# A change to a kernel

A Trainium2 kernel in Tile. Each change is traced through the code before it is run; then its result is given, and at the end why.

## The inputs

From the reference program:

~~~python
kernel_name = 'mk_rec_standalone_d1_rec_5d73a8'
def setup_inputs(seed: int = 0):
    np.random.seed(seed)
    _w = jnp.asarray
    def _rec_inputs():
        import jax
        import jax.numpy as jnp
        _rk = jax.random.key(seed)
        r_feat = -0.000292821 + 1.00034 * jax.random.normal(jax.random.fold_in(_rk, 1), (16384, 256), jnp.float32)
        r_bids = jax.random.randint(jax.random.fold_in(_rk, 2), (16384,), 0, 8, jnp.int32)
        return r_feat, r_bids
    r_feat, r_bids = _rec_inputs()
    def _L0_rec_setup():
        import jax, jax.numpy as jnp
        import numpy as np
        B = 8
        LMAX = 3072
        IN_DIM = 256
        RED = 8
        EPS = 1e-05
        NEG = -1000000000.0
        key = jax.random.key(seed)
        ks = jax.random.split(key, 8)
        N = 16384
        d = IN_DIM
        dqk = d // RED
        feat = jax.random.normal(ks[0], (N, d), jnp.float32)
        bids = jnp.sort(jax.random.randint(ks[1], (N,), 0, B)).astype(jnp.int32)
        s = 1.0 / np.sqrt(d)
        Wq = jax.random.normal(ks[2], (d, dqk), jnp.float32) * s
        Wk = jax.random.normal(ks[3], (d, dqk), jnp.float32) * s
        Wv = jax.random.normal(ks[4], (d, d), jnp.float32) * s
        Wt = jax.random.normal(ks[5], (d, d), jnp.float32) * s
        gamma = jnp.ones((d,), jnp.float32)
        beta = jnp.zeros((d,), jnp.float32)
        return {'feat': feat, 'bids': bids, 'Wq': Wq, 'Wk': Wk, 'Wv': Wv, 'Wt': Wt, 'gamma': gamma, 'beta': beta}
    _L0_rec_all = _L0_rec_setup()
    _L0_rec_in = {k: v for k, v in _L0_rec_all.items() if k in ('Wq', 'Wk', 'Wv', 'Wt', 'gamma', 'beta', )}
    del _L0_rec_all
    return {
        "r_feat": r_feat,
        "r_bids": r_bids,
        "L0_rec_Wq": _L0_rec_in["Wq"],
        "L0_rec_Wk": _L0_rec_in["Wk"],
        "L0_rec_Wv": _L0_rec_in["Wv"],
        "L0_rec_Wt": _L0_rec_in["Wt"],
        "L0_rec_gamma": _L0_rec_in["gamma"],
        "L0_rec_beta": _L0_rec_in["beta"],
    }
~~~

## The kernel

This version passes the check below. Parts that the changes do not touch are left out, as marked.

~~~python
from contextlib import ExitStack
import concourse.bass as bass
import concourse.tile as tile
from concourse import mybir
from concourse.bass import ds, ts
from concourse.masks import make_identity
from concourse._compat import with_exitstack
F32 = mybir.dt.float32
I32 = mybir.dt.int32
BF16 = mybir.dt.bfloat16
F16 = mybir.dt.float16
AF = mybir.ActivationFunctionType
# ... lines 13 to 16 left out
P = 128
NB = 8
LMAX = 3072
# ... lines 20 to 24 left out
FT = 6
FW = FT * P
# ... lines 27 to 42 left out
):
    nc = tc.nc
    N, D = feat.shape
    DQ = wq.shape[1]
    J = N // P
    DH = D // P
# ... lines 49 to 55 left out
    ident = const.tile([P, P], F32, name="ident")
    make_identity(nc, ident)
    ones = const.tile([P, P], F32, name="ones")
# ... lines 59 to 66 left out
    with ExitStack() as att:
        keep = att.enter_context(tc.tile_pool(name="keep", bufs=1))
        n_bc = keep.tile([P, NB], F32, name="n_bc")
# ... lines 70 to 73 left out
        wvt = keep.tile([P, DH, D], F32, name="wvt")
        with ExitStack() as prep:
            pp = prep.enter_context(tc.tile_pool(name="prep", bufs=1))
            pps = prep.enter_context(tc.tile_pool(name="prep_ps", bufs=1, space=PSUM))
# ... lines 78 to 103 left out
            irow = pp.tile([P, P], F32, name="irow")
            iota_f(irow, [[1, P]], 0, 0, [P, P], "irow_i")
            pcol = pp.tile([P, 1], F32, name="pcol")
            iota_f(pcol, [[0, 1]], 0, 1, [P, 1], "pcol_i")
            ecol = pp.tile([P, NB], F32, name="ecol")
# ... lines 109 to 131 left out
            first = pp.tile([P, NB], F32, name="first")
# ... lines 133 to 135 left out
            less = pp.tile([NB, P], F32, name="less")
            hit = pp.tile([NB, P], F32, name="hit")
            mid = pp.tile([NB, 1], F32, name="mid")
            go = pp.tile([NB, 1], F32, name="go")
# ... lines 140 to 173 left out
            st_bc = pp.tile([P, NB], F32, name="st_bc")
# ... lines 175 to 178 left out
            def over_e(x):
                return x.unsqueeze(1).to_broadcast(S3)
            m3 = pp.tile(S3, F32, name="m3")
            w3 = pp.tile(S3, F32, name="w3")
            o3 = pp.tile(S3, F32, name="o3")
# ... lines 184 to 189 left out
            def tmp(name):
                return pp.tile([P, J], F32, name=name)
# ... lines 192 to 214 left out
            cbeg = pp.tile([P, NB], F32, name="cbeg")
# ... lines 216 to 252 left out
            edge = pp.tile([P, 2, NB], F32, name="edge")
# ... lines 254 to 283 left out
        seg = att.enter_context(tc.tile_pool(name="seg", bufs=1))
        work = att.enter_context(tc.tile_pool(name="work", bufs=2))
# ... lines 286 to 290 left out
        acc = seg.tile([P, CT, D], F32, name="acc")
        den = seg.tile([P, CT], F32, name="den")
        nmax = seg.tile([P, CT], F32, name="nmax")
        for b in range(NB):
# ... lines 295 to 314 left out
            with tc.tile_pool(name=f"psA{b}", bufs=2, space=PSUM) as psA:
# ... lines 316 to 325 left out
                    xT = work.tile([P, DH, CH], F32, tag="xT", name=f"xT{b}")
# ... lines 327 to 348 left out
            with tc.tile_pool(name=f"psB{b}", bufs=2, space=PSUM) as psB:
# ... lines 350 to 378 left out
                            po = psB.tile([P, D], F32, tag="po", name=f"po{b}")
# ... lines 380 to 400 left out
    GT = 8
    fin = ctx.enter_context(tc.tile_pool(name="fin", bufs=1))
    io = ctx.enter_context(tc.tile_pool(name="io", bufs=3))
    psF = ctx.enter_context(tc.tile_pool(name="psF", bufs=1, space=PSUM))
    tt = [fin.tile([P, GT, D], F32, name=f"tt{g}") for g in range(J // GT)]
# ... lines 406 to 435 left out
        sq = io.tile([P, GT, D], F32, tag="y", name=f"sq{g}")
# ... lines 437 to 441 left out
    nc.vector.tensor_mul(stat["scale"], stat["scale"], gamma_bc)
# ... lines 443 to 448 left out
        nc.vector.tensor_tensor(y, tt[g], over_tokens(stat["scale"]), ALU.mult)
# ... lines 450 to 452 left out
ENGINES = ("PE", "ACT", "DVE", "POOL", "SP")
# ... lines 454 to 459 left out
class Program:
    def __init__(self, nc):
# ... lines 462 to 472 left out
        self.loose, self.done = nc.alloc_semaphore("of_rows"), nc.alloc_semaphore("groups_done")
# ... lines 474 to 476 left out
    def box(self, ap):
        name = ap.tensor.name
        pat = [tuple(x) for x in ap.ap]
        if name not in self.where:
            lo = ap.offset
            hi = lo + sum((n - 1) * s for s, n in pat) + 1
            return name, 0, 1, lo, hi
        space, base, elem = self.where[name]
        pitch = 1
# ... lines 486 to 500 left out
    def op(self, eng, emit, reads=(), writes=(), dma=False, after=(), loose=False, quiet=False):
        o = Op()
        o.n = len(self.ops)
        o.eng, o.emit, o.dma, o.when = eng, emit, dma, self.when
# ... lines 505 to 537 left out
    def settle(self, o, deps):
        eng = o.eng
# ... lines 540 to 571 left out
        for d in sorted(dma_want, key=lambda x: -x.n):
            if not mask >> d.bit & 1:
                waits.append(d)
                mask |= 1 << d.bit
                clock, mask = self.merge((clock, mask), d.know)
        for e, (s, d) in sorted(want.items(), key=lambda x: -x[1][1].n):
            if clock.get(e, 0) < s:
                waits.append(d)
# ... lines 580 to 596 left out
    def register(self, eng, e, ap, hi, lo=0):
        def emit(x):
            self.regs[(eng, e)] = x.value_load(ap, min_val=lo, max_val=hi)
        self.op(eng, emit, [ap], [], quiet=True)
# ... lines 601 to 603 left out
        self.op(eng, emit, quiet=True)
    def values_of_waits(self):
# ... lines 606 to 626 left out
        done, at = set(), {e: 0 for e in ENGINES}
        moved = True
        while moved:
            moved = False
            for e, ops in order.items():
                while at[e] < len(ops) and all(d.carrier in done for d in ops[at[e]].waits):
# ... lines 633 to 635 left out
        for e, ops in order.items():
            assert at[e] == len(ops), (e, at[e], len(ops), [(d.eng, d.n) for d in ops[at[e]].waits])
        return order
    def run(self):
        nc = self.nc
        order = self.values_of_waits()
        sems = {e: nc.alloc_semaphore(f"at_{e}") for e in ENGINES}
# ... lines 643 to 661 left out
        def stream(eng):
            ops = order[eng]
            def go(e):
                k = 0
                while k < len(ops):
                    o = ops[k]
                    if o.when is None:
                        emit(e, o)
                        k += 1
                        continue
                    end = k
                    while end < len(ops) and ops[end].when == o.when:
                        end += 1
                    with e.If(self.regs[(eng, o.when[0])] > o.when[1]):
                        for x in ops[k:end]:
                            emit(e, x)
                    k = end
# ... lines 679 to 688 left out
        self.pg, self.when = pg, when
    def __enter__(self):
        self.old, self.pg.when = self.pg.when, self.when
    def __exit__(self, *_):
        self.pg.when = self.old
class Fast(Program):
    def given(self, e, k):
        return _Given(self, (e, k))
    def mm(self, out, lhsT, rhs, start=True, stop=True):
        return self.op(
            "PE", lambda e: e.matmul(out, lhsT, rhs, start=start, stop=stop, skip_group_check=True),
            [lhsT, rhs], [out],
        )
    def tr(self, out, in_, ident):
        return self.op("PE", lambda e: e.transpose(out, in_, ident), [in_, ident], [out])
    def act(self, out, in_, func, bias=0.0, scale=1.0):
        more = [x for x in (bias, scale) if not isinstance(x, (int, float))]
        return self.op(
            "ACT", lambda e: e.activation(out, in_, func, bias=bias, scale=scale), [in_, *more], [out]
        )
    def copy(self, eng, out, in_):
        if eng == "ACT":
            return self.op("ACT", lambda e: e.copy(out, in_), [in_], [out])
        return self.op(eng, lambda e: e.tensor_copy(out, in_), [in_], [out])
    def tt(self, out, a, b, op, eng="DVE"):
        return self.op(eng, lambda e: e.tensor_tensor(out, a, b, op), [a, b], [out])
    def ts(self, out, a, s1, op0, s2=None, op1=ALU.bypass, accum=None, eng="DVE"):
        more = [x for x in (s1, s2) if x is not None and not isinstance(x, (int, float))]
        outs = [out] if accum is None else [out, accum]
        return self.op(
            eng,
            lambda e: e.tensor_scalar(out, a, s1, s2, op0, op1, accum_out=accum)
            if accum is not None
            else e.tensor_scalar(out, a, s1, s2, op0, op1),
            [a, *more], outs,
        )
    def stt(self, out, a, s, b, op0, op1, accum=None):
        more = [s] if not isinstance(s, (int, float)) else []
        outs = [out] if accum is None else [out, accum]
        return self.op(
            "DVE",
            lambda e: e.scalar_tensor_tensor(out, a, s, b, op0, op1, accum_out=accum)
            if accum is not None
            else e.scalar_tensor_tensor(out, a, s, b, op0, op1),
            [a, b, *more], outs,
        )
    def red(self, out, in_, op=ALU.add):
        return self.op("DVE", lambda e: e.tensor_reduce(out, in_, AX.X, op), [in_], [out])
    def scan(self, out, a, b):
        return self.op(
            "DVE", lambda e: e.tensor_tensor_scan(out, a, b, 0.0, ALU.mult, ALU.add), [a, b], [out]
        )
    def recip(self, out, in_):
        return self.op("DVE", lambda e: e.reciprocal(out, in_), [in_], [out])
    def tr32(self, out, in_):
        return self.op("DVE", lambda e: e.transpose(out, in_), [in_], [out])
    def set(self, eng, out, value):
        return self.op(eng, lambda e: e.memset(out, value), [], [out])
    def iota(self, out, pattern, mult):
        return self.op(
            "POOL",
            lambda e: e.iota(
                out, pattern=pattern, base=0, channel_multiplier=mult, allow_small_or_imprecise_dtypes=True
            ),
            [], [out],
        )
    def dma(self, queue, out, in_, after=()):
        return self.op(queue, lambda e: e.dma_start(out, in_), [in_], [out], dma=True, after=after)
    def gather(self, out, table, ind, n, track=True):
        return self.op(
            "POOL",
            lambda e: e.indirect_dma_start(
                out=out, out_offset=None, in_=table,
                in_offset=bass.IndirectOffsetOnAxis(ap=ind, axis=0), bounds_check=n - 1, oob_is_err=False,
            ),
            [ind, table] if track else [ind], [out], dma=True,
        )
# ... lines 766 to 774 left out
def fast_path(nc, feat, bids, wq, wk, wv, wt, gamma, beta, out, bad):
    N, D = feat.shape
    DQ = wq.shape[1]
    J = N // P
    DH = D // P
    assert J == P and N == P * J and DH == 2 and DQ == 32
    GT = 8
    NG = J // GT
    NL = NB + 1
    TT = NB * FT
    QA, QB = 4 * P, 2 * P
    pg = Fast(nc)
    room = ExitStack()
    start = nc._sbuf_addr_for_side("left")
    start += -start % 64
    end = start
    plan = []
    def at(name, shape, dtype, off):
        h = nc.alloc_sbuf_tensor_at(name, shape, dtype, offset=off)
        pg.place(h, "SB", off, mybir.dt.size(dtype))
        return h
    def new(name, shape, dtype=F32):
        nonlocal end
        size = mybir.dt.size(dtype)
        for d in shape[1:]:
            size *= d
        plan.append((name, shape, dtype, end))
        h = at(name, shape, dtype, end)
        end += size + -size % 32
        return h
# ... lines 805 to 814 stand in the diff
    q[0], k[0] = new("q0", [P, FT * P]), new("k0", [P, 2, P])
    pa[0] = new("pa0", [P, FT, QA])
    vs[0] = new("vs0", [P, FT, D + 1])
    xT = new("xT", [P, DH, FT * P])
    w4, wvt = new("w4", [P, DH, P]), new("wvt", [P, DH, D])
    junk = [new("junk0", [P, P]), new("junk1", [P, P])]
    q[1], k[1] = new("q1", [P, FT * P]), new("k1", [P, 2, P])
    pa[1] = new("pa1", [P, FT, QA])
    vs[1] = new("vs1", [P, FT, D + 1])
    pb = new("pb", [P, FT, QB])
    sq = [new(f"sq{i}", [P, D]) for i in range(4)]
    NF = 9
    fb = [at(f"f{i}", [P, GT, D], F32, addr(lm) + 8192 * i) for i in range(NF)]
    assert end >= addr(lm) + 8192 * NF
    ident, ones, irow = new("ident", [P, P]), new("ones", [P, P]), new("irow", [P, P])
    ones_n = new("ones_n", [P, P])
    acc = new("acc", [P, 2, D])
    by_reads = new("by_reads", [P, 3, P])
    ecat = new("ecat", [P, 2, D])
# ... lines 834 to 838 left out
    ye = at("ye", [P, D], F32, addr(acc) + 1024)
    yh = at("yh", [P, D], BF16, addr(acc))
# ... lines 841 to 854 stand in the diff
    eps_t, spot, spot2 = new("eps_t", [P, 1]), new("spot", [P, 1]), new("spot2", [P, 1])
    armf, arm = new("armf", [1, NB]), new("arm", [1, 2 * NB], I32)
# ... lines 857 to 863 left out
    odd, over = new("odd", [P, 1]), new("over", [P, NL])
    good = new("good", [P, TT])
# ... lines 866 to 873 stand in the diff
    def tmp(name, shape, dtype=F32):
        nonlocal tmp_at
        size = mybir.dt.size(dtype)
        for d in shape[1:]:
            size *= d
        h = at(name, shape, dtype, tmp_at)
        tmp_at += size + -size % 32
        assert tmp_at <= tmp_end
        return h
    wv_sb, wt_sb, wvT = tmp("wv_sb", [P, DH, D]), tmp("wt_sb", [P, DH, D]), tmp("wvT", [P, DH, D])
    zt = tmp("zt", [P, D])
    b_i, bs_i = (tmp(x, [P, J], I32) for x in ("b_i", "bs_i"))
    tri, onesb, sm, sa, sc_ = (
# ... lines 887 to 911 stand in the diff
        pg.place(h, f"PS{i}", 0, 4)
        bank.append(h)
    ps_s, ps_o, ps_m = bank[0:4], bank[4:6], bank[6:8]
    turn = [0]
    def nb():
        turn[0] += 1
        return ps_m[turn[0] % 2]
    ORDER = (0, 1, 2, 3, 4, 5, 6, 15, 14, 13, 12, 7, 8, 9, 10, 11)
    t_rows = nc.dram_tensor("t_rows", [NB * FW, D], F32, kind="Internal").ap()
    row_of = nc.dram_tensor("row_of", [N, 1], I32, kind="Internal").ap()
# ... lines 922 to 924 left out
    def over_e(x, n=NB):
        return x.unsqueeze(1).to_broadcast([P, n, J])
# ... lines 927 to 932 left out
    pg.dma("SP", w4[:, :, 3 * DQ : 4 * DQ], wk.rearrange("(h p) m -> p h m", p=P))
    pg.dma("ACT", wv_sb[:], wv.rearrange("(h p) m -> p h m", p=P))
# ... lines 935 to 945 stand in the diff
    pg.set("DVE", one_b[:], 1.0)
# ... lines 947 to 963 stand in the diff
        for b in bank[h]:
            pg.copy(
                "ACT", b[:].rearrange("p (n c) -> p n c", n=4), ones[:].unsqueeze(1).to_broadcast([P, 4, P])
# ... lines 967 to 978 stand in the diff
    pg.set("POOL", ones_n[:], 1.0 / N)
    pg.set("POOL", rdens[:], 1.0)
# ... lines 981 to 989 left out
    def prefix(lo, hi, ps=None):
        n = hi - lo
        ps = ps or nb()
        last = lm[:, lo:hi, J - 1 : J].rearrange("p e x -> p (e x)")
# ... lines 994 to 1005 stand in the diff
        def last_():
            up = min(hi, NB)
# ... lines 1008 to 1020 stand in the diff
            pg.ts(reads_r[:, at_ : at_ + T], rcol[:, 0:T], n_bc[:, e : e + 1], ALU.is_lt)
# ... lines 1022 to 1048 stand in the diff
        return finish
    def present(e, t):
# ... lines 1051 to 1070 left out
        lo, n = c * QA, (QA if c == 0 else QB)
# ... lines 1072 to 1127 left out
    def attend(e, u):
        po = ps_o[u % 2]
# ... lines 1130 to 1136 left out
    def attended(e, u):
        po = ps_o[u % 2]
        m = e * FT + u
        last = e == NB - 1
        with present(e, u if last else 0):
            pg.recip(rdens[:, m : m + 1], po[:, D : D + 1])
        if last and u >= 4:
            pg.set("DVE", spot2[:], 0.0)
        with present(e, u if last else 0):
            pg.act(tk[:, m, :], po[:, 0:D], AF.Identity, scale=rdens[:, m : m + 1])
            if last:
                pg.act(sq[m % 4][:], po[:, 0:D], AF.Square, scale=rdens[:, m : m + 1])
        if last and u >= 4:
            pg.copy("ACT", spot[:], ones[:, 0:1])
        if u in (3, 5):
            lo, n = (0, 4) if u == 3 else (4, 2)
            r = e * FW + lo * P
# ... lines 1154 to 1156 left out
            )
    def mark(po):
        pg.mm(po[:, 510:511], ident[:], ones[:, 0:1])
    def square(e, u):
        m = e * FT + u
        pg.act(sq[m % 4][:], tk[:, m, :], AF.Square)
# ... lines 1163 to 1190 stand in the diff
            pg.tr(b[:, h * P : (h + 1) * P], wv_sb[:, h, m * P : (m + 1) * P], ident[:])
        pg.copy("ACT", wvT[:, m, :], b[:, 0:D])
    def wv_wt(h):
        b = bank[2 + h]
        for m in range(DH):
            pg.mm(b[:, 0:D], wvT[:, m, h * P : (h + 1) * P], wt_sb[:, m, :], start=(m == 0), stop=(m == 1))
        pg.copy("ACT", wvt[:, h, :], b[:, 0:D])
# ... lines 1198 to 1217 stand in the diff
        pg.stt(own1[:], tok[:], st_hi[:, e : e + 1], own1[:], ALU.is_lt, ALU.mult)
        pg.stt(lose[:], tok[:], st_bc[:, e : e + 1], same[:], ALU.is_lt, ALU.mult)
        pg.tt(lose[:], lose[:], own1[:], ALU.mult)
        pg.tt(own1[:], own1[:], lose[:], ALU.subtract)
        pg.scan(lm[:, e, 0:J], ones[:], own1[:])
    bx = [bank[0], bank[1]]
# ... lines 1224 to 1252 stand in the diff
    for eng in ("PE", "ACT", "DVE"):
        pg.register(eng, 0, tiles_i[0:1, 0:1], 2)
    project(0, 0)
# ... lines 1256 to 1267 stand in the diff
    for i, g in enumerate(ORDER):
        pg.set("POOL", turn_of[:, g : g + 1], float(i + 1))
# ... lines 1270 to 1274 left out
    values(0, 2)
    mark(ps_o[0])
# ... lines 1277 to 1282 stand in the diff
    list_tests(2, FT, 1)
    last_()
    pg.tr32(gb[:].rearrange("p s i -> p (s i)"), graw[:].rearrange("p s i -> p (s i)"))
    work = []
# ... lines 1287 to 1290 left out
    def everyone():
# ... lines 1292 to 1298 left out
        def d():
            pg.ts(below[:], pos[:], -float(LMAX), ALU.is_lt)
            pg.ts(above[:], pos[:], float(LMAX), ALU.is_ge)
            pg.ts(neg[:], pos[:], 0.0, ALU.is_lt)
            pg.tt(lose[:], neg[:], below[:], ALU.subtract)
# ... lines 1304 to 1312 stand in the diff
        def g():
            for go in prefix(4, NL, ps_s[3]):
# ... lines 1315 to 1331 left out
            pg.copy("DVE", armf[:], tiles_i[:])
# ... lines 1333 to 1338 left out
    def tables():
        def a():
            pg.ts(frow[:], ecol[:], float(FW), ALU.mult)
# ... lines 1342 to 1396 stand in the diff
            pg.stt(at1[:], at1[:], float(NB), above[:], ALU.add, ALU.mult)
            pg.stt(
# ... lines 1399 to 1402 left out
        def i():
            ed = edge[:].rearrange("p s e -> p (s e)").unsqueeze(1).to_broadcast([P, NB, 2 * NB])
            for u in range(FT):
                pg.ts(
# ... lines 1407 to 1414 stand in the diff
            pg.gather(ridl[:, t : t + 1], row_of, idxo[:, t : t + 1], N)
        for t in range(LT):
# ... lines 1417 to 1431 left out
    def one_hot():
        C = NG // 2
        def part(c):
            def go():
                x = eb[c % 2]
                for r in range(2):
                    pg.dma(
                        "SP", x[64 * r : 64 * r + 6 * NB, :],
                        edge_of[ORDER[2 * c + r] * GT * P : (ORDER[2 * c + r] + 1) * GT * P].unsqueeze(0).to_broadcast(
                            [6 * NB, GT * P]
                        ),
                    )
            def end():
# ... lines 1445 to 1450 stand in the diff
        todo = [ps[0][0]]
        for c in range(C):
# ... lines 1453 to 1458 left out
    def group_in(i, after=()):
# ... lines 1460 to 1464 left out
    lag, ready = [], []
    steps = {0: (1, 2, 3, 4, 5), 1: (0, 1, 2, 4, 5), 2: (0, 2, 3, 5), 3: (0, 1, 2, 3, 5)}
# ... lines 1467 to 1472 stand in the diff
        list_tests(3, FT)
    todo = everyone()
    work.extend([*todo[0:2], third, *todo[2:]])
    for e in range(NB - 1):
        n = e + 1
# ... lines 1478 to 1488 stand in the diff
                first = list_half(ahead, 0, ps_s[2])
            if e == 4 and u == 2:
# ... lines 1491 to 1493 left out
            attend(e, u)
            if ahead < NB and u == 0:
# ... lines 1496 to 1502 stand in the diff
            if e == 5 and 1 <= u < 1 + LT:
# ... lines 1504 to 1556 left out
                    pg.register("POOL", e_, tiles_i[0:1, e_ : e_ + 1], 2)
    slot(99)
    e = NB - 1
    b_e, sums = ps_m
# ... lines 1561 to 1568 left out
    for u in range(4):
# ... lines 1570 to 1591 left out
        if u == 1:
# ... lines 1593 to 1599 stand in the diff
    group_in(6)
# ... lines 1601 to 1607 left out
    for u in (4, 5, 3):
        m = e * FT + u
        with present(e, u):
            pg.mm(sums[:, 0:D], by_reads[:, u - 3, :], tk[:, m, :], start=False, stop=(u == 3))
            pg.mm(sums[:, D : 2 * D], by_reads[:, u - 3, :], sq[m % 4][:], start=False, stop=(u == 3))
    choose_rows(3)
    for i in range(7, NF):
        group_in(i)
    for t in range(LT):
# ... lines 1617 to 1631 left out
    scale, shift = ss[:, 0:D], ss[:, D : 2 * D]
# ... lines 1633 to 1702 left out
    for e in range(NB):
        pg.op("POOL", lambda x, e=e: (x.wait_ge(done, 1), x.wait_ge(done, pg.regs[("POOL", ("g", e))])), [], [])
# ... lines 1705 to 1710 left out
    for eng in ENGINES:
# ... lines 1712 to 1714 left out
    pg.op("POOL", lambda x: (x.wait_ge(done, 1), x.wait_ge(done, pg.regs[("POOL", "lastg")])), [], [])
# ... lines 1716 to 1721 left out
    first, last = min(s.num for s in held), max(s.num for s in held)
    assert (pg.loose.num, pg.done.num) == (first, first + 1)
    nc.gpsimd.sem_clear(range(first + 2, last + 1))
    nc.gpsimd.wait_ge(pg.loose, pg.regs[("POOL", "writes")])
    nc.gpsimd.sem_inc(pg.done, 1)
    nc.gpsimd.dma_reset(range(first, last + 1))
    nc.gpsimd.sem_clear(range(first, first + 2))
# ... lines 1729 to 1731 left out
def whole(nc, feat, bids, wq, wk, wv, wt, gamma, beta, out):
    with nc.sbuf_tensor("bad", [P, 1], I32) as bad:
        regs, marks = fast_path(nc, feat, bids, wq, wk, wv, wt, gamma, beta, out, bad)
        engines = {"PE": nc.tensor, "ACT": nc.scalar, "DVE": nc.vector, "POOL": nc.gpsimd, "SP": nc.sync}
        for name, eng in engines.items():
# ... lines 1737 to 1754 left out
def kernel(**inputs):
# ... lines 1756 to 1760 left out
    for name in _INS:
        a = np.ascontiguousarray(inputs[name])
        arrays[f"in_{name}"] = a
        args.append(
            nc.dram_tensor(f"in_{name}", a.shape, mybir.dt.from_np(a.dtype), kind="ExternalInput").ap()
        )
    for i, (shape, dtype) in enumerate(_OUTS):
        dt = mybir.dt.from_np(np.dtype(dtype))
        args.append(nc.dram_tensor(f"out_{i}", shape, dt, kind="ExternalOutput").ap())
# ... lines 1770 to 1772 left out
~~~

## The check

Each version is built for the chip and then run in the instruction-level simulator with its race detector on. The run must end, and the outputs must be finite and agree with the reference within bounds. A version can fail by a data race, a semaphore race, a deadlock, NaN or inf, wrong values, a read of memory that it has not written, or a refusal by the build. The simulator fills memory that was never written with NaN and refuses most reads of bytes that still belong to an earlier tile. Tile gives a tile its slot at its first write; tiles of one tag take their slots in the order in which the code first writes them, while other ready work may be reordered; a deadlock over slots is found when the kernel is built. The race detector takes semaphore waits and drains, with what follows from them, as order. Queue order serves between TensorE's matmuls and transposes, except in the row-tile case below; on another engine it does not order a compute instruction's write after an earlier compute instruction's read, whatever the distance. It also counts as data races, when nothing orders them, two engines on one PSUM bank and 32-partition quadrant, reads included; two matmuls from different row tiles of one tiling mode into one bank and quadrant; and two Pool instructions in which different Q7 cores both read or both write the same 16 partitions, the cores being counted from each operand's start partition. A wait on an engine's compute instruction covers its earlier compute instructions. Most reads of SBUF or PSUM bytes last written under another tensor's name are refused, padding included.

## Change 1, to the kernel above

~~~diff
--- before.py
+++ after.py
@@ -805,10 +805,10 @@
     def addr(h):
         return pg.where[h.name][1]
     xs = new("xs", [P, TT, D])
+    hot = new("hot", [P, NG // 2, GT, P], BF16)
     tk = new("tk", [P, TT, D])
-    hot = new("hot", [P, NG // 2, GT, P], BF16)
     pa, vs, q, k = [None] * 2, [None] * 2, [None] * 2, [None] * 2
-    lm = new("lm", [P, NL, J + 3], BF16)
+    lm, dl = new("lm", [P, NL, J], BF16), new("dl", [P, 2, J + 2], BF16)
     ge = new("ge", [P, 2, FT * P], BF16)
     it16 = new("it16", [P, FT * P], F16)
     pos, below, above = new("pos", [P, J]), new("below", [P, J]), new("above", [P, J])
@@ -841,14 +841,18 @@
     y3 = at("y3", [P, D], BF16, addr(acc) + 512)
     pcol, pm, emod = new("pcol", [P, 1]), new("pm", [P, 1]), new("emod", [P, 1])
     ecol, rcol = new("ecol", [P, NB]), new("rcol", [P, FT])
-    cbeg, cend, n_bc = new("cbeg", [P, NL]), new("cend", [P, NL]), new("n_bc", [P, NL])
+    cbeg, n_bc = new("cbeg", [P, NL]), new("n_bc", [P, NL])
     n_1 = new("n_1", [P, NL])
     later = new("later", [P, 2])
     rsq, cnt7, e7, ew = new("rsq", [P, D]), new("cnt7", [P, 2]), new("e7", [P, 2]), new("ew", [P, 2, FT])
+    hc, wc, s7 = new("hc", [P, NG // 2]), new("wc", [P, 1]), new("s7", [P, 2])
+    e8, eof, off, first_p = new("e8", [P, 1]), new("eof", [P, 2]), new("off", [P, 1]), new("first_p", [P, 1])
+    crow, cown, cidx = new("crow", [32, 1], I32), new("cown", [32, 1]), new("cidx", [32, 1], I32)
+    cdiag = new("cdiag", [32, 2 * NB])
     mask, idx = new("mask", [P, TT]), new("idx", [P, TT + LT], I32)
     reads_r, rdens = new("reads_r", [P, TT]), new("rdens", [P, TT])
     jd = new("jd", [P, 2 * FT])
-    jc, lr, pad = new("jc", [P, FT]), new("lr", [P, FT]), new("pad", [P, FT])
+    jc = new("jc", [P, FT])
     xsum, negx, cqk, rc = new("xsum", [P, 2]), new("negx", [P, 2]), new("cqk", [P, 1]), new("rc", [P, 1])
     rid_f, one_b = new("rid_f", [P, 2, LT]), new("one_b", [P, 1], BF16)
     eidx, ridl, idxo = new("eidx", [P, 1], I32), new("ridl", [P, LT], I32), new("idxo", [P, LT], I32)
@@ -866,8 +870,7 @@
     zrow, gbase, frow = new("zrow", [P, NB]), new("gbase", [P, NB]), new("frow", [P, NB])
     edge = new("edge", [P, 2, NB])
     pick, ecf = new("pick", [P, 2 * NB]), new("ecf", [P, 1])
-    both = new("both", [P, 2, 2, NB])
-    we = new("we", [2 * NB, P])
+    we = new("we", [P, P])
     cnt_f, turn_of = new("cnt_f", [P, NL]), new("turn_of", [1, NG])
     tmp_at = addr(tk) + (3 * FT - 2) * D * 4
     tmp_end = addr(tk) + TT * D * 4
@@ -887,25 +890,28 @@
         tmp("tri", [P, P], BF16), tmp("onesb", [P, P], BF16), tmp("sm", [P, P]), tmp("sa", [P, P]),
         tmp("sc", [P, P]),
     )
+    dif, shf = tmp("dif", [P, P], BF16), tmp("shf", [P, P], BF16)
     bs_f, own0, own1, neg = (tmp(x, [P, J]) for x in ("bs_f", "own0", "own1", "neg"))
     nwi, wfl = tmp("nwi", [P, 2], I32), tmp("wfl", [P, 2])
     less, hit1, hit2, popc, stv, lowp = (
         tmp(x, [P, NB]) for x in ("less", "hit1", "hit2", "popc", "stv", "lowp")
     )
     graw = tmp("graw", [P, 2, 32])
-    o3 = tmp("o3", [P, NB, J])
-    m3, w3 = tmp("m3", [P, NB, J]), tmp("w3", [P, NB, J])
+    o3 = tmp("o3", [P, NB, J], BF16)
+    m3, w3 = tmp("m3", [P, NB, J], BF16), tmp("w3", [P, NB, J])
+    own_b = tmp("own_b", [P, J], BF16)
     b_f, tok, same, own = (tmp(x, [P, J]) for x in ("b_f", "tok", "same", "own"))
     lose, row = (tmp(x, [P, J]) for x in ("lose", "row"))
     pci = tmp("pci", [P, 1], I32)
     st_bc, st_lo, st_hi = (tmp(x, [P, NB]) for x in ("st_bc", "st_lo", "st_hi"))
-    at1, at2, row1 = tmp("at1", [P, J]), tmp("at2", [P, J]), tmp("row1", [P, J])
+    at1, at2 = tmp("at1", [P, J]), tmp("at2", [P, J])
     at_h = tmp("at_h", [P, J], BF16)
     row_i = tmp("row_i", [P, J], I32)
     g16, gcmp = tmp("g16", [1, NG]), tmp("gcmp", [1, NB, NG])
     gcmp2 = at("gcmp2", [1, NB, NG], F32, addr(row))
     grp, parts_i = tmp("grp", [1, NB]), tmp("parts_i", [P, 1], I32)
-    room.enter_context(nc.sbuf_tensor("arena", [P, (end - start + 127) // 4], F32))
+    pitch = (end - start + 127) // 4
+    arena = room.enter_context(nc.sbuf_tensor("arena", [P, (end - start + 127) // 4], F32))
     bank = []
     for i in range(8):
         h = room.enter_context(nc.psum_tensor(f"ps{i}", [P, 512], F32))
@@ -935,11 +941,11 @@
     pg.dma("ACT", wt_sb[:], wt.rearrange("(h p) m -> p h m", p=P))
     pg.iota(irow[:], [[1, P]], 0)
     pg.iota(pcol[:], [[0, 1]], 1)
+    pg.set("POOL", zt[:], 0.0)
     pg.iota(pci[:], [[0, 1]], 1)
     pg.iota(ecol[:], [[1, NB]], 0)
-    pg.set("POOL", zt[:], 0.0)
+    pg.iota(it16[:], [[1, FT * P]], 0)
     pg.iota(rcol[:], [[P, FT]], 1)
-    pg.iota(it16[:], [[1, FT * P]], 0)
     pg.iota(tok[:], [[1, J]], J)
     pg.set("DVE", ones[:], 1.0)
     pg.set("DVE", onesb[:], 1.0)
@@ -947,17 +953,14 @@
     pg.set("DVE", bs_i[96:P, :], -1)
     pg.ts(tri[:], irow[:], pcol[:], ALU.is_gt)
     pg.ts(pm[:], pcol[:], float(PS), ALU.is_lt)
-    pg.copy("DVE", lm[:, :, J + 2 : J + 3], pcol[:].unsqueeze(1).to_broadcast([P, NL, 1]))
+    pg.ts(shf[:], irow[:], pcol[:], ALU.subtract, 1.0, ALU.is_equal)
+    pg.stt(dif[:], irow[:], pcol[:], shf[:], ALU.is_equal, ALU.subtract)
+    pg.ts(dl[:, :, J : J + 1], pcol[:].unsqueeze(1).to_broadcast([P, 2, 1]), 0.0, ALU.is_gt, float(J), ALU.mult)
     pg.ts(nwi[:, 0:1], pci[:], -1, ALU.mult)
     pg.tt(nwi[:, 0:1], nwi[:, 0:1], pci[:], ALU.bitwise_and)
     pg.copy("DVE", wfl[:, 0:1], nwi[:, 0:1])
     pg.tt(wfl[:, 1:2], pcol[:], wfl[:, 0:1], ALU.subtract)
     pg.tt(wfl[:, 0:1], pcol[:], wfl[:, 0:1], ALU.add)
-    pg.ts(sa[:], irow[:], pcol[:], ALU.is_ge)
-    pg.stt(sm[:], irow[:], wfl[:, 0:1], sa[:], ALU.is_lt, ALU.mult)
-    pg.ts(sc_[:], irow[:], wfl[:, 1:2], ALU.is_ge)
-    pg.tt(sm[:], sm[:], sc_[:], ALU.subtract)
-    pg.tt(sm[:], sm[:], sa[:], ALU.add)
     for eng in ENGINES:
         pg.leave(eng)
     def blank(h):
@@ -967,12 +970,8 @@
             )
     def zero_rows(e):
         pg.copy("ACT", xs[:, e * FT : (e + 1) * FT, :], zt[:].unsqueeze(1).to_broadcast([P, FT, D]))
+    zero_rows(0)
     blank(slice(4, 6))
-    zero_rows(0)
-    blank(slice(0, 4))
-    for g in (1, 2):
-        pg.copy("ACT", w4[:, :, g * DQ : (g + 1) * DQ], w4[:, :, 0:DQ])
-    zero_rows(1)
     pg.dma("SP", bs_i[0 : P - PS, :], bids2[PS:P, :])
     pg.set("POOL", reads_r[:], 0.0)
     pg.set("POOL", eps_t[:], EPS)
@@ -994,12 +993,7 @@
         pg.mm(ps[:, 0:n], tri[:], last)
         pg.mm(ps[:, n : 2 * n], onesb[:], last)
         def first():
-            head = lm[:, lo:hi, J : J + 1].rearrange("p e x -> p (e x)")
-            rest = lm[:, lo:hi, J + 1 : J + 2].rearrange("p e x -> p (e x)")
             pg.copy("DVE", cbeg[:, lo:hi], ps[:, 0:n])
-            pg.copy("DVE", head, cbeg[:, lo:hi])
-            pg.tt(cend[:, lo:hi], cbeg[:, lo:hi], last, ALU.add)
-            pg.tt(rest, cbeg[:, lo:hi], head, ALU.subtract)
         def then():
             pg.copy("DVE", n_bc[:, lo:hi], ps[:, n : 2 * n])
             pg.ts(n_1[:, lo:hi], ps[:, n : 2 * n], 1.0, ALU.max)
@@ -1008,13 +1002,16 @@
             pg.ts(armf[:, lo:up], n_bc[0:1, lo:up], 4.0 * P, ALU.is_ge)
             pg.stt(tiles_i[:, lo:up], n_bc[0:1, lo:up], 5.0 * P, armf[:, lo:up], ALU.is_ge, ALU.add)
         return first, then, last_
+    def spread(e, ps=None, eng="ACT"):
+        b = (ps or nb())[:, QB : QB + J]
+        pg.mm(b, dif[:], lm[:, e, :], start=True, stop=False)
+        pg.mm(b, shf[:], lm[:, e, J - 1 : J].to_broadcast([P, J]), start=False, stop=True)
+        pg.copy(eng, dl[:, e % 2, 0:J], b)
     def list_tests(e, T, part=None):
         if part != 1:
-            pg.ts(ge[:, 0, 0 : T * P], it16[:, 0 : T * P], cbeg[:, e : e + 1], ALU.is_ge)
-            pg.ts(ge[:, 1, 0 : T * P], it16[:, 0 : T * P], cend[:, e : e + 1], ALU.is_ge, -1.0, ALU.mult)
+            pg.ts(ge[:, e % 2, 0 : T * P], it16[:, 0 : T * P], cbeg[:, e : e + 1], ALU.is_ge)
         if part == 0:
             return
-        pg.ts(pad[:, 0:T], rcol[:, 0:T], n_bc[:, e : e + 1], ALU.is_ge, float(N), ALU.mult)
         if e < NB:
             at_ = e * FT
             pg.ts(mask[:, at_ : at_ + T], rcol[:, 0:T], n_1[:, e : e + 1], ALU.is_ge, NEG, ALU.mult)
@@ -1022,27 +1019,21 @@
     came = {}
     def list_half(e, h, ps):
         at_ = e * FT
-        s3 = slice(3 * h, 3 * h + 3)
-        pc = ps[:, 0 : 3 * (J + 3)].rearrange("p (t x) -> p t x", t=3)
+        pc = ps[:, 0 : 3 * (J + 1)].rearrange("p (t x) -> p t x", t=3)
         for t in range(3):
-            for s in range(2):
-                pg.mm(
-                    pc[:, t, :], ge[:, s, (3 * h + t) * P : (3 * h + t + 1) * P], lm[:, e, :],
-                    start=(s == 0), stop=(s == 1),
-                )
-        def col(c):
-            return pc[:, :, J + c : J + c + 1].rearrange("p t x -> p (t x)")
+            c = 3 * h + t
+            pg.mm(pc[:, t, :], ge[:, e % 2, c * P : (c + 1) * P], dl[:, e % 2, 0 : J + 1])
         def finish():
-            pg.tt(lr[:, s3], rcol[:, s3], col(0), ALU.subtract)
-            pg.tt(lr[:, s3], lr[:, s3], col(1), ALU.subtract)
             for t in range(3):
                 c = 3 * h + t
                 pg.ts(
-                    junk[t % 2][:], pc[:, t, 0:J], lr[:, c : c + 1], ALU.is_le, None, ALU.add,
+                    junk[t % 2][:], pc[:, t, 0:J], rcol[:, c : c + 1], ALU.is_le, None, ALU.add,
                     accum=jc[:, c : c + 1],
                 )
-            pg.tt(jc[:, s3], jc[:, s3], pad[:, s3], ALU.add)
-            pg.stt(idx[:, at_ + 3 * h : at_ + 3 * h + 3], col(2), float(J), jc[:, s3], ALU.mult, ALU.add)
+            pg.tt(
+                idx[:, at_ + 3 * h : at_ + 3 * h + 3], pc[:, :, J : J + 1].rearrange("p t x -> p (t x)"),
+                jc[:, 3 * h : 3 * h + 3], ALU.add,
+            )
             for t in range(3 * h, 3 * h + 3):
                 if e < NB:
                     came[e] = pg.gather(xs[:, at_ + t, :], feat, idx[:, at_ + t : at_ + t + 1], N, track=False)
@@ -1163,28 +1154,44 @@
     def moments(e, u):
         m = e * FT + u
         one = reads_r[:, m : m + 1]
-        pg.stt(acc[:, 0, :], tk[:, m, :], one, acc[:, 0, :], ALU.mult, ALU.add)
-        pg.stt(acc[:, 1, :], sq[m % 4][:], one, acc[:, 1, :], ALU.mult, ALU.add)
+        far = (addr(sq[m % 4]) - addr(tk)) // 4 - m * D
+        at_ = tk[:, m, :]
+        two = bass.AP(arena, (addr(tk) - start) // 4 + m * D, [[pitch, P], [far, 2], [1, D]])
+        pg.op(
+            "DVE",
+            lambda e: e.scalar_tensor_tensor(acc[:], two, one, acc[:], ALU.mult, ALU.add),
+            [at_, sq[m % 4][:], one, acc[:]], [acc[:]],
+        )
     cast_bids()
     pg.ts(own0[:], b_f[:], 0.0, ALU.is_equal, pm[:], ALU.mult)
     pg.scan(lm[:, 0, 0:J], ones[:], own0[:])
     first, then, last_ = prefix(0, 1)
+    spread(0)
+    for g in (1, 2):
+        pg.copy("ACT", w4[:, :, g * DQ : (g + 1) * DQ], w4[:, :, 0:DQ])
+    zero_rows(1)
     pg.ts(less[:], ecol[:], b_f[:, 0:1], ALU.is_gt)
+    pg.ts(sa[:], irow[:], pcol[:], ALU.is_ge)
+    first()
+    list_tests(0, FT, 0)
+    h0 = list_half(0, 0, ps_s[2])
+    pg.stt(sm[:], irow[:], wfl[:, 0:1], sa[:], ALU.is_lt, ALU.mult)
+    pg.ts(sc_[:], irow[:], wfl[:, 1:2], ALU.is_ge)
+    h0()
+    h1 = list_half(0, 1, ps_s[3])
+    pg.tt(sm[:], sm[:], sc_[:], ALU.subtract)
+    pg.tt(sm[:], sm[:], sa[:], ALU.add)
     sA, sB = ps_o
     pg.mm(sA[:, 0:NB], sm[:], less[:])
     pg.mm(sB[:, 256:257], sm[:], ones[:, 0:1])
-    first()
-    list_tests(0, FT, 0)
-    h0 = list_half(0, 0, nb())
     then()
+    pg.ts(ident[:], irow[:], pcol[:], ALU.is_equal)
     pg.ts(popc[:, 0:1], sB[:, 256:257], 7.0, ALU.add, 0.5, ALU.mult)
     pg.ts(hit1[:], sA[:, 0:NB], popc[:, 0:1], ALU.is_equal)
     pg.mm(sB[:, 0:NB], b_f[:], hit1[:])
-    h1 = list_half(0, 1, nb())
+    h1()
+    pg.tt(less[:], sB[:, 0:NB], ecol[:], ALU.is_lt)
     list_tests(0, FT, 1)
-    h0()
-    pg.tt(less[:], sB[:, 0:NB], ecol[:], ALU.is_lt)
-    pg.ts(ident[:], irow[:], pcol[:], ALU.is_equal)
     def wv_turned(m):
         b = bank[m]
         for h in range(DH):
@@ -1198,20 +1205,19 @@
     pg.mm(sA[:, 0:NB], sm[:], less[:])
     wv_turned(0)
     wv_turned(1)
-    h1()
     pg.ts(hit2[:], sA[:, 0:NB], popc[:, 0:1], ALU.is_equal)
     pg.ts(lowp[:], less[:], pcol[:], ALU.add)
     pg.tt(lowp[:], lowp[:], hit2[:], ALU.mult)
     pg.ts(stv[:], hit1[:], pcol[:], ALU.mult, float(J), ALU.mult)
     pg.tt(stv[:], stv[:], lowp[:], ALU.add)
-    wv_wt(0)
     pg.mm(sB[:, 0:NB], ones[:], stv[:])
     pg.copy("DVE", bs_f[:], bs_i[:])
     pg.tt(same[:], bs_f[:], b_f[:], ALU.is_equal)
     pg.copy("DVE", st_bc[:], sB[:, 0:NB])
     pg.ts(st_lo[:], st_bc[:], -float(LMAX), ALU.add)
     pg.ts(st_hi[:], st_bc[:], float(LMAX), ALU.add)
-    zero_rows(2)
+    pg.ts(rc[:], n_bc[:, 0:1], float(P), ALU.min, 1.0, ALU.max)
+    pg.recip(rc[:], rc[:])
     def owners(e):
         pg.ts(own1[:], b_f[:], float(e), ALU.is_equal)
         pg.stt(own1[:], tok[:], st_lo[:, e : e + 1], own1[:], ALU.is_ge, ALU.mult)
@@ -1224,29 +1230,29 @@
     def turned(t):
         for h in range(DH):
             pg.tr(bx[h][:, t * P : (t + 1) * P], xs[:, t, h * P : (h + 1) * P], ident[:])
-    last_()
-    owners(1)
     turned(0)
     for h in range(DH):
         pg.red(xsum[:, h : h + 1], bx[h][:, 0:P])
+    pg.ts(negx[:], xsum[:], rc[:], ALU.mult, -1.0, ALU.mult)
+    wv_wt(0)
+    turned(1)
+    for h in range(DH):
+        pg.mm(sA[:, 0:1], w4[:, h, :], negx[:, h : h + 1], start=(h == 0), stop=(h == 1))
+    last_()
+    owners(1)
+    turned(2)
     wv_wt(1)
-    turned(1)
     first, then, last_ = prefix(1, 2)
-    pg.ts(rc[:], n_bc[:, 0:1], float(P), ALU.min, 1.0, ALU.max)
-    pg.recip(rc[:], rc[:])
-    pg.ts(negx[:], xsum[:], rc[:], ALU.mult, -1.0, ALU.mult)
+    spread(1, ps_s[3])
+    pg.ts(cqk[:], sA[:, 0:1], -1.0, ALU.mult)
     first()
     list_tests(1, FT, 0)
-    turned(2)
-    for h in range(DH):
-        pg.mm(sA[:, 0:1], w4[:, h, :], negx[:, h : h + 1], start=(h == 0), stop=(h == 1))
     for h in range(DH):
         into_xT(h, 0, QB, bx[h][:, 0:QB])
     h0, h1 = list_half(1, 0, ps_s[2]), list_half(1, 1, ps_s[3])
     turned(3)
     then()
     list_tests(1, FT, 1)
-    pg.ts(cqk[:], sA[:, 0:1], -1.0, ALU.mult)
     for h in range(DH):
         into_xT(h, QB, QA, bx[h][:, QB:QA])
     h0()
@@ -1256,12 +1262,13 @@
     xt_rest(0)
     h1()
     last_()
-    for e in range(3, NB):
+    for e in range(2, NB):
         pg.dma("SP", xs[:, e * FT : (e + 1) * FT, :], zt[:].unsqueeze(1).to_broadcast([P, FT, D]), [came[1]])
     pg.set("POOL", acc[:], 0.0)
     pg.set("POOL", xl[:], 0.0)
     pg.set("POOL", tl[:], 0.0)
     pg.set("POOL", ridl[:], NB * FW)
+    pg.set("POOL", crow[:], 30000)
     pg.set("POOL", ecat[:], 0.0)
     for x in eb:
         pg.set("POOL", x[:], 99.0)
@@ -1277,6 +1284,7 @@
     pg.copy("ACT", spot[:], ones[:, 0:1])
     owners(2)
     first, then, last_ = prefix(2, 3)
+    spread(2)
     first()
     list_tests(2, FT, 0)
     then()
@@ -1304,9 +1312,9 @@
             pg.tt(lose[:], lose[:], same[:], ALU.mult)
             pg.tt(own[:], below[:], above[:], ALU.add)
             pg.tt(own[:], own[:], lose[:], ALU.add)
-            pg.ts(own[:], own[:], -1.0, ALU.mult, 1.0, ALU.add)
+            pg.ts(own_b[:], own[:], -1.0, ALU.mult, 1.0, ALU.add)
         def f():
-            pg.tt(o3[:], m3[:], over_e(own[:]), ALU.mult)
+            pg.tt(o3[:], m3[:], over_e(own_b[:]), ALU.mult)
             for e in range(4, NB):
                 pg.scan(lm[:, e, 0:J], ones[:], o3[:, e, :])
             pg.scan(lm[:, NB, 0:J], ones[:], lose[:])
@@ -1342,55 +1350,65 @@
             pg.stt(gbase[:], frow[:], 1.0, cbeg[:, 0:NB], ALU.subtract, ALU.add)
             pg.tt(w3[:], lm[:, 0:NB, 0:J], over_j(gbase[:]), ALU.add)
         def b():
-            pg.tt(o3[:], m3[:], over_e(own[:]), ALU.mult)
             pg.tt(w3[:], w3[:], o3[:], ALU.mult)
         def c():
             by_token(row[:], w3[:])
-            pg.copy("DVE", row_i[:], row[:])
+            pg.ts(at1[:], own[:], 30000.0, ALU.mult)
+            pg.tt(row_i[:], row[:], at1[:], ALU.add)
             pg.dma("SP", row_of.rearrange("(p j) x -> p (j x)", j=J), row_i[:])
-            pg.ts(row1[:], row[:], 1.0, ALU.add)
-            pg.tt(row1[:], row1[:], own[:], ALU.mult)
-        def side_row(side, a_, c_):
-            def go():
-                pg.ts(at1[:], pos[:], float(a_), ALU.is_equal)
-                pg.stt(at2[:], pos[:], float(c_), at1[:], ALU.is_equal, ALU.add)
-                pg.tt(at2[:], at2[:], row1[:], ALU.mult)
-                pg.tt(w3[:], m3[:], over_e(at2[:]), ALU.mult)
-                pg.red(both[:, 0, side, :], w3[:])
-            return go
-        def side_count(side, off):
-            def go():
-                pg.tt(w3[:], m3[:], over_e(off), ALU.mult)
-                pg.red(both[:, 1, side, :], w3[:])
-            return go
+        def near():
+            pg.ts(parts_i[:], pci[:], NB - 1, ALU.bitwise_and)
+            pg.copy("DVE", e8[:], parts_i[:])
+            pg.ts(parts_i[:], pci[:], NB, ALU.bitwise_and)
+            pg.ts(off[:], parts_i[:], (LMAX - 1) / NB, ALU.mult)
+            pg.ts(parts_i[:], pci[:], 2 * NB, ALU.bitwise_and)
+            pg.stt(off[:], parts_i[:], -float(LMAX) / (2 * NB), off[:], ALU.mult, ALU.add)
+            pg.stt(
+                pick[:, 0:NB], irow[:, 0:NB], e8[:], st_bc[:], ALU.is_equal, ALU.mult, accum=first_p[:]
+            )
+            pg.tt(off[:], off[:], first_p[:], ALU.add)
+            pg.ts(first_p[:], off[:], 0.0, ALU.is_lt, 4.0 * N, ALU.mult)
+            pg.tt(cidx[:], off[0:32, :], first_p[0:32, :], ALU.add)
+            pg.ts(eof[:, 0:1], e8[:], float(FW), ALU.mult)
+            pg.ts(eof[:, 1:2], e8[:], float(FW), ALU.mult, float(FW), ALU.add)
+            pg.ts(parts_i[:], pci[:], 2 * NB - 1, ALU.bitwise_and)
+            pg.copy("DVE", emod[:], parts_i[:])
+            pg.ts(parts_i[:], pci[:], 6 * NB, ALU.bitwise_and)
+            pg.ts(later[:, 0:1], parts_i[:], float(2 * NB), ALU.is_ge)
+            pg.ts(later[:, 1:2], parts_i[:], float(4 * NB), ALU.is_ge)
+            pg.gather(crow[:], row_of, cidx[:], N)
         def g():
+            pg.ts(cown[:], crow[:], eof[0:32, 0:1], ALU.is_ge)
+            pg.stt(cown[:], crow[:], eof[0:32, 1:2], cown[:], ALU.is_lt, ALU.mult)
+            pg.stt(cown[:], crow[:], 1.0, cown[:], ALU.add, ALU.mult)
+            pg.ts(cdiag[:], irow[0:32, 0 : 2 * NB], emod[0:32, :], ALU.is_equal, cown[:], ALU.mult)
             ps = ps_s[3]
-            pg.mm(ps[:, 0 : 2 * NB], ones[:], both[:, 0, :, :].rearrange("p s e -> p (s e)"))
-            pg.mm(ps[0 : 2 * NB, 256 : 256 + P], both[:, 1, :, :].rearrange("p s e -> p (s e)"), ones[:])
-            pg.mm(ps[:, 32:34], ones[:], both[:, 1, :, NB - 1])
+            pg.mm(ps[:, 0 : 2 * NB], ones[0:32, :], cdiag[:])
             e_ps = ps[:, 0 : 2 * NB].rearrange("p (s e) -> p s e", s=2)
             pg.ts(edge[:], e_ps, 0.0, ALU.is_equal)
             pg.stt(zrow[:], frow[:], 1.0, n_bc[:, 0:NB], ALU.add, ALU.add)
             for side in range(2):
                 pg.tt(edge[:, side, :], edge[:, side, :], zrow[:], ALU.mult)
             pg.tt(edge[:], edge[:], e_ps, ALU.add)
-            pg.ts(we[:], ps[0 : 2 * NB, 256 : 256 + P], 1.0 / N, ALU.mult)
-            pg.ts(parts_i[:], pci[:], 2 * NB - 1, ALU.bitwise_and)
-            pg.copy("DVE", emod[:], parts_i[:])
-            pg.ts(parts_i[:], pci[:], 6 * NB, ALU.bitwise_and)
-            pg.ts(later[:, 0:1], parts_i[:], float(2 * NB), ALU.is_ge)
-            pg.ts(later[:, 1:2], parts_i[:], float(4 * NB), ALU.is_ge)
-            pg.copy("DVE", cnt7[:], ps[:, 32:34])
-            pg.ts(e7[:], edge[:, :, NB - 1], float((NB - 1) * FW + 1), ALU.subtract)
-            for side in range(2):
-                pg.ts(ew[:, side, :], rcol[:], e7[:, side : side + 1], ALU.is_equal, cnt7[:, side : side + 1], ALU.mult)
-            pg.tt(ew[:, 0, :], ew[:, 0, :], ew[:, 1, :], ALU.add)
             pg.stt(
                 pick[:], irow[:, 0 : 2 * NB], emod[:], edge[:].rearrange("p s e -> p (s e)"),
                 ALU.is_equal, ALU.mult, accum=ecf[:],
             )
             pg.ts(zrow[:, 0:1], ecf[:], float((NB - 1) * FW), ALU.is_gt, float(N), ALU.mult)
             pg.stt(eidx[:], ecf[:], 1.0, zrow[:, 0:1], ALU.subtract, ALU.add)
+        def counts():
+            pg.red(wc[:], hc[:])
+            pg.ts(first_p[:], later[:, 0:1], -1.0, ALU.mult, 1.0, ALU.add)
+            pg.ts(we[:], ones_n[:], wc[:], ALU.mult, first_p[:], ALU.mult)
+            for side in range(2):
+                pg.ts(s7[:, side : side + 1], emod[:], float(side * NB + NB - 1), ALU.is_equal)
+            ps = ps_s[3]
+            pg.mm(ps[:, 0:2], we[:], s7[:])
+            pg.ts(cnt7[:], ps[:, 0:2], float(N), ALU.mult)
+            pg.ts(e7[:], edge[:, :, NB - 1], float((NB - 1) * FW + 1), ALU.subtract)
+            for side in range(2):
+                pg.ts(ew[:, side, :], rcol[:], e7[:, side : side + 1], ALU.is_equal, cnt7[:, side : side + 1], ALU.mult)
+            pg.tt(ew[:, 0, :], ew[:, 0, :], ew[:, 1, :], ALU.add)
         def h():
             pg.ts(at1[:], b_f[:], 99.0, ALU.subtract)
             pg.tt(at2[:], at1[:], below[:], ALU.mult)
@@ -1407,8 +1425,7 @@
                     sel[:, u, :].rearrange("p (r c) -> p r c", r=NB), ed, float((NB - 1) * FW + 1), ALU.subtract,
                     rcol[:, u : u + 1], ALU.is_equal,
                 )
-        return [a, b, c, side_row(0, 0, -LMAX), side_row(1, LMAX - 1, -1), side_count(0, below[:]),
-                side_count(1, above[:]), h, g], i
+        return [a, b, c, near, h, g], i, counts
     def others():
         pg.ts(idxo[:], idx[:, TT : TT + LT], float(LMAX), ALU.add)
         for t in range(LT):
@@ -1445,6 +1462,7 @@
                 pg.ts(
                     hot[:, c, :, :].rearrange("e i (a b) -> e i a b", a=GT),
                     eb[c % 2][:].rearrange("e (a i b) -> e i a b", a=GT, i=GT), emod[:], ALU.is_equal,
+                    None, ALU.add, accum=hc[:, c : c + 1],
                 )
             return go, end
         ps = [part(c) for c in range(C)]
@@ -1467,6 +1485,7 @@
     def third():
         owners(3)
         first, then, last_ = prefix(3, 4, ps_s[3])
+        spread(3, ps_s[3])
         first()
         then()
         last_()
@@ -1478,11 +1497,11 @@
         for eng in ("PE", "ACT", "DVE"):
             pg.register(eng, n, tiles_i[0:1, n : n + 1], 2)
         if e == 1:
-            todo, choose = tables()
+            todo, choose, counts = tables()
             work.extend(todo)
         if e == 2:
             work.extend(one_hot())
-            work.append(choose)
+            work.extend([counts, choose])
         ahead = e + 2
         for u in range(FT):
             if ahead < NB and u == 0:
@@ -1496,7 +1515,10 @@
                 first()
                 second = list_half(ahead, 1, ps_s[3])
             if e == 4 and u == 1:
+                spread(NB)
                 list_tests(NB, LT)
+            if 1 <= e < 5 and u == 2:
+                spread(e + 3, ps_s[3])
             if e == 4 and u == 2:
                 lost()
                 others()
@@ -1593,7 +1615,7 @@
             pg.act(ecat[:, 1, :], ecat[:, 0, :], AF.Square)
         if u == 2:
             pg.mm(
-                sums[:], we[:], ecat[0 : 2 * NB, :, :].rearrange("p s d -> p (s d)"), start=True, stop=False
+                sums[:], we[:], ecat[:].rearrange("p s d -> p (s d)"), start=True, stop=False
             )
             scores(e, 1, None)
     group_in(5)
~~~

### Trace

1. The diff, hunk by hunk.
- 805: `hot` moves before `tk`; `lm` shrinks to [P,9,128] bf16; new `dl` [P,2,130] bf16.
- 841: `cend`, `lr`, `pad` go; new `hc`, `wc`, `s7`, `e8`, `eof`, `off`, `first_p`, `crow`, `cown`, `cidx`, `cdiag`.
- 866: `both` goes; `we` becomes [P,P].
- 887: new tmp `dif`, `shf`, `own_b`; `o3`, `m3` bf16; `row1` goes; `arena`, `pitch` named.
- 935, 947: Pool order; `shf`, `dif`, `dl[:, :, J]` written; the `sm` build moves.
- 967: `blank(slice(0, 4))` removed; `zero_rows` and `w4` copies move.
- 994 to 1019: new `spread` (PSUM columns 256:384); `ge` slot `e % 2`; one matmul per tile in `list_half`.
- 1163: `moments` is one instruction over `arena`; prologue reordered, h0/h1 use `ps_s[2]`, `ps_s[3]`.
- 1198 to 1284: reorder; `xs` group 2 zeroed by DMA; `crow` set; `spread(1)`, `spread(2)`.
- 1304 to 1425: `tables` rewritten with `near`, `g`, `counts`.
- 1462: `accum=hc`. 1485 to 1515: further `spread` calls. 1615: `we`, `ecat` over 128 partitions.

2. Space. `lm` loses 64 B, `dl` adds 544 B, `we` stays 512 B per partition, the small tiles add a few hundred bytes. `assert end >= addr(lm) + 8192 * NF` needs 73728 B after `lm`; `pa[0]`, `pa[1]` (12288 each), `vs` (2 × 6176), `xT`, `pb` (6144 each), `q` (6144), `k` (2048), `sq` (4096), `ge` (3072), `lm`, `dl`, `it16`, `pos` group, `w4`, `wvt`, `junk` (10048) give 74624. It holds, and the span grew. The tmp region shrinks: −4096 −512 +512 +256. Moving `hot` shifts `tk`, and with it the tmp region placed from `addr(tk)`; aliases on left-out lines cannot be checked.

3. List arithmetic. `shf[p,i]` is 1 for i = p+1; `dif` = identity − `shf`. `spread` gives `dl[i,j]` = lm[i,j] − lm[i−1,j] + lm[i−1,127]. For rank r, `ge` selects partitions 0..q with cbeg ≤ r. The sum telescopes to lm[q,j] + cbeg[q]. Counting j with that value ≤ r gives the position, and column J sums to 128q. For r ≥ n, q = 127, jc = 128 and idx = 16384 = N, out of bounds as `pad` gave. Values of `dl` lie in [−128, 256], exact in bf16. Arithmetic agrees.

4. `dl` slot reuse. `spread(e + 3)` at u == 2 writes slot (e+1)%2, while `list_half(e + 2)` at u == 0 reads slot e%2. At e == 4, `spread(NB)` writes slot 0 at u == 1, after list 6 read it at u == 0. The half of list 8 that `lost()` finishes reads slot 0 at u == 2, and `spread(7)` writes slot 1. `spread(4)` at e == 1 needs `lm[:,4]` from `everyone()`; its timing is on left-out lines. `ge` slot at e == 4: list 8 uses slot 0 and list 7 slot 1; where list 7's test is issued is not printed. No clash on printed lines.

5. Does `spread` overwrite unread PSUM? `pc` spans 3 × 129 = 387 columns, overlapping 256:384. `spread(1, ps_s[3])` comes after `h1()` of list 0 and before `list_half(1, 1, ps_s[3])`. `spread(e+3, ps_s[3])` at u == 2 follows `second` created at u == 0; where `second()` is called is left out. `spread(NB)` uses `nb()` at u == 1 and shifts the `turn` parity; its neighbours are not printed. In `third`, `prefix` uses columns 0:2 and `spread` 256:384; its `start=True` clears bits only, not data, as the Trainium skill page "PSUM — Partial Sum Buffer" states. ACT copies from that bank while DVE `first()` reads it. `box` lines 486 to 500 and `op` lines 505 to 537 decide whether read against read on a bank is ordered; they are left out. This stays the open risk.

6. Removed `blank(slice(0, 4))`. Banks 0 and 1 get columns 0:256 from `wv_turned` transposes before the copy reads 0:D; `turned(t)` writes before `red` and `into_xT`. Banks 2 and 3 are written by `list_half` and `wv_wt` before reads of those columns. Whether `scores` reads unwritten columns under skipped `present` blocks is left out. `wv_wt(0)` writes bank 2 after `h0()`, `wv_wt(1)` bank 3 after `h1()` and before `spread(1)`; copies follow directly.

7. `sA[:, 0:1]`: the group accumulates `negx` after `hit2` read `sA[:, 0:NB]`; `cqk` reads it after `spread(1)`, which uses another bank. `w4` copies come earlier. `rc` follows `then()`. Ordered as needed.

8. The `arena` read in `moments`. The offset is `(addr(tk) - start) // 4 + m * D`. `start` was rounded up to 64, while `arena` is placed by the allocator; it has 124 B of slack, so its base may be below `start`. An unaligned base would shift the read; the base value is not printed. The step `far` in elements: `tk` is followed by 48 KiB minus m KiB, then about 70.5 KiB to `sq`; for m = 0, 49152 + about 70500 + slot = about 119700 B, 29900 elements; with slot 3 and m = 3, the same. Below the 32768 limit stated in the Trainium skill page "SBUF — State Buffer", which explains moving `hot`. The build accepts the step.

9. Names. The bytes read through `two` were last written as `tk` (`pg.act(tk[:, m, :], ...)`) and as `sq0..3` (`square`). The emitted instruction reads them as `arena`; the lists `[at_, sq[m % 4][:], ...]` only drive the waits. Nothing writes `arena` under its own name. The check refuses most reads of bytes last written under another tensor's name. The call sites of `moments` are left out, but its first call meets this on every schedule.

10. Remaining places. `crow` is set to 30000 by Pool, then gathered with out-of-bounds rows skipped; `cidx` is fp32 to I32, partitions 0:32, both inputs starting at 0. `row_i` adds 30000 where `own` (now the complement) is 1. `ridl` gathers from `row_of` could meet those values; its use is left out. `hc` columns 0..7 are written by `one_hot` ends before `counts`, appended after them. `we` is zero from partition 16 by `first_p`; `ecat` is zeroed by Pool and finite. `matmul` operands pair bf16 with bf16 and fp32 with fp32. A `bitwise`-derived I32 input to `mult` is small and exact. bf16 output of `hot` with an fp32 accumulator: the Trainium skill does not say it is refused. `dl[:, :, J+1]` is never read.

11. Weighing. The list arithmetic closes; the PSUM same-bank reads and build checks are possible but rest on left-out lines. The `arena` read of bytes written as `tk` and `sq` follows from printed lines and is certain once `moments` runs. The forecast is a refused read of another tensor's data.

Verdict before the run: it reads memory that it has not written, or goes out of bounds (chance of passing: 24 in 100).

### Result

The version read memory that it had not written, or went out of bounds.

~~~text
RuntimeError: Attempt to read data for sbuf tensor arena (id: 175) accessed memory that's potentially conflicting with
  - tk_51 (line 793, 
~~~

## Trying a fix

Step 9 found it: the refused tensor `arena` is read only by `two` in `moments`, and `tk_51`, created at line 793 in `at`, is the tile written there. The message is cut before any `sq` name. Each half must be read under its own name.

~~~diff
--- before.py
+++ after.py
@@ -1155,12 +1155,6 @@
         m = e * FT + u
         one = reads_r[:, m : m + 1]
-        far = (addr(sq[m % 4]) - addr(tk)) // 4 - m * D
-        at_ = tk[:, m, :]
-        two = bass.AP(arena, (addr(tk) - start) // 4 + m * D, [[pitch, P], [far, 2], [1, D]])
-        pg.op(
-            "DVE",
-            lambda e: e.scalar_tensor_tensor(acc[:], two, one, acc[:], ALU.mult, ALU.add),
-            [at_, sq[m % 4][:], one, acc[:]], [acc[:]],
-        )
+        pg.stt(acc[:, 0, :], tk[:, m, :], one, acc[:, 0, :], ALU.mult, ALU.add)
+        pg.stt(acc[:, 1, :], sq[m % 4][:], one, acc[:, 1, :], ALU.mult, ALU.add)
     cast_bids()
     pg.ts(own0[:], b_f[:], 0.0, ALU.is_equal, pm[:], ALU.mult)
~~~

Both instructions read `tk` and `sq` through the names that wrote them, and `acc` receives the same two sums, so no access to `arena` remains. No space or PSUM use is added; the DVE gains one instruction per call. The run had already reached `moments`, so the early list code was executed. The rewritten edge rows, the later `spread` calls and the bf16 `o3` could still hide a second fault, which keeps the forecast moderate. Chance of passing: 66 in 100.

The patched version passed the check.

The run confirms that the printed fault sat in the fused operand of `moments` and shows no second one in the rest of the change; the patched version was not run on a chip. It cures the fault, since each half is read under the name that wrote it. It gives up one part of the change, the single instruction over both buffers. `arena` and `pitch` stay bound without use. The other hunks passed together, none alone.

## Why change 1 failed

The deciding rule is the check's own: most reads of bytes last written under another tensor's name are refused, and this one was. The list given to `pg.op` records reads for the waits and does not rename the operand that is emitted. Before the change `moments` read `tk` and `sq` through their own handles in two instructions. For the chip the failing operand is unsettled, not run: the Trainium skill page "SBUF — State Buffer" has later steps running along the same partition, so the bytes are right only if `arena` begins at `start`, which is not printed.

The trace in hindsight. Step 9 decided it. Step 2 is false by 32 B in its sum, "give 74624": `lm`, `dl`, `it16`, the `pos` group, `w4`, `wvt` and `junk` take 10016 B, not 10048, so the buffers it names add up to 74592 B, still above 73728. Step 8's "70.5 KiB" is false in its unit: from the end of `tk` to `sq` it is 70496 B, about 68.8 KiB, which gives a step of 29912 elements at m = 0, under 32768; the build accepted it. Step 10 is false in "`we` is zero from partition 16": `later` tests `pci` masked with 6 * NB = 48, which is 0 again on partitions 64 to 79, so `first_p` is 1 there and `we` keeps the counts of the second group that `one_hot` loads from partition 64; this had no part in the failure. The first run settles the build doubts of steps 2, 8 and 10. Steps 4, 5 and 6 rested on left-out lines; the patched version leaves those places alone and passed. The base of `arena`, doubted in step 8, stays unknown; the patched version no longer reads through it.

To carry over. When two instructions are fused by a hand-built access pattern that spans two buffers, check the tensor the pattern is built on against the names that wrote those bytes. For most reads, the bytes of both blocks must have been last written under that same tensor's name for the check to accept the read.
